# A change to a kernel

A Trainium2 kernel in raw Bass. Each change is traced through the code before it is run; then its result is given, and at the end why.

## The inputs

From the reference program:

~~~python
kernel_name = 'mk_decoder_preln_d4_seqx_r8_3357f6'
~~~

The reference program's inputs, by name, type and shape:

~~~text
x: float32 [8, 128, 128]
ctx_1024: float32 [8, 128, 128]
mask_BxSxS2_bf0: bool [8, 128, 128]
L0_attn_Wq: float32 [128, 1024]
L0_attn_Wkv: float32 [128, 64]
L0_attn_null_kv: float32 [64]
L0_attn_Wout: float32 [1024, 128]
L0_xattn_Wk: float32 [128, 128]
L0_xattn_bk: float32 [128]
L0_xattn_Wq: float32 [128, 128]
L0_xattn_bq: float32 [128]
L0_xattn_Wv: float32 [128, 128]
L0_xattn_bv: float32 [128]
L0_xattn_W1: float32 [128, 512]
L0_xattn_b1: float32 [512]
L0_xattn_W2: float32 [512, 128]
L0_xattn_b2: float32 [128]
L0_ffn_w_gate: float32 [512, 128]
L0_ffn_w_up: float32 [512, 128]
L0_ffn_w_down: float32 [128, 512]
L1_attn_in_proj_w: float32 [644, 128]
L1_attn_conv_w: float32 [384, 4]
L1_attn_conv_b: float32 [384]
L1_attn_init_states: float32 [4, 64, 64]
L1_attn_dt_bias: float32 [4]
L1_attn_A_log: float32 [4]
L1_attn_D: float32 [4]
L1_attn_norm_w: float32 [256]
L1_attn_out_proj_w: float32 [128, 256]
L1_xattn_wq_w: float32 [128, 128]
L1_xattn_wq_b: float32 [128]
L1_xattn_wk_w: float32 [128, 128]
L1_xattn_wk_b: float32 [128]
L1_xattn_wv_w: float32 [128, 128]
L1_xattn_wv_b: float32 [128]
L1_xattn_wo_w: float32 [128, 128]
L1_xattn_wo_b: float32 [128]
L1_ffn_router_scale: float32 [128]
L1_ffn_router_w: float32 [128, 8]
L1_ffn_gating_w: float32 [8, 2, 256, 128]
L1_ffn_linear_w: float32 [8, 256, 128]
L1_ffn_per_expert_scale: float32 [8]
L2_attn_Wq: float32 [128, 768]
L2_attn_Wk: float32 [128, 768]
L2_attn_Wv: float32 [128, 1536]
L2_attn_Wg: float32 [128, 1536]
L2_attn_Wo: float32 [1536, 128]
L2_attn_conv_q: float32 [768, 4]
L2_attn_conv_k: float32 [768, 4]
L2_attn_conv_v: float32 [1536, 4]
L2_attn_Wgk: float32 [128, 12]
L2_attn_Wb: float32 [128, 12]
L2_attn_b_b: float32 [12]
L2_attn_A_log: float32 [12]
L2_attn_dt_bias: float32 [12]
L2_attn_g_norm_weight: float32 [128]
L2_xattn_w_q: float32 [128, 128]
L2_xattn_b_q: float32 [128]
L2_xattn_w_k: float32 [128, 128]
L2_xattn_b_k: float32 [128]
L2_xattn_w_v: float32 [128, 128]
L2_xattn_b_v: float32 [128]
L2_xattn_w_o: float32 [128, 128]
L2_xattn_b_o: float32 [128]
L2_ffn_router_w: float32 [64, 128]
L2_ffn_correction_bias: float32 [64]
L2_ffn_up_w: float32 [64, 128, 64]
L2_ffn_down_w: float32 [64, 64, 128]
L2_ffn_shared_up_w: float32 [128, 256]
L2_ffn_shared_down_w: float32 [256, 128]
L3_attn_w_r: float32 [128, 128]
L3_attn_w_k: float32 [128, 128]
L3_attn_w_v: float32 [128, 128]
L3_attn_w_g: float32 [128, 128]
L3_attn_w_o: float32 [128, 128]
L3_attn_time_maa_k: float32 [128]
L3_attn_time_maa_v: float32 [128]
L3_attn_time_maa_r: float32 [128]
L3_attn_time_maa_g: float32 [128]
L3_attn_time_decay: float32 [16]
L3_attn_time_faaaa: float32 [16]
L3_attn_ln_g: float32 [128]
L3_attn_ln_b: float32 [128]
L3_xattn_Wq: float32 [128, 128]
L3_xattn_Wk: float32 [128, 128]
L3_xattn_Wv: float32 [128, 128]
L3_xattn_Wo: float32 [128, 128]
L3_ffn_W1: float32 [8, 128, 512]
L3_ffn_b1: float32 [8, 512]
L3_ffn_W2: float32 [8, 512, 128]
L3_ffn_b2: float32 [8, 128]
L3_ffn_Wr: float32 [128, 8]
L3_ffn_br: float32 [8]
~~~

## The kernel

This version passes the check below. Parts that the changes do not touch are left out, as marked.

~~~python
import numpy as np
import concourse.bass as bass
from concourse import mybir
F32 = mybir.dt.float32
BF16 = mybir.dt.bfloat16
U8 = mybir.dt.uint8
ALU = mybir.AluOpType
ACT = mybir.ActivationFunctionType
X = mybir.AxisListType.X
B, T, D = 8, 128, 128
H, HD = 16, 8
TOK = B * T
HALF = 512
# ... lines 14 to 21 left out
def pipeline(engine, step, per, lag, units=None):
# ... lines 23 to 55 left out
def bc(ap, axis, n):
    a = ap.unsqueeze(axis)
    shape = list(a.shape)
    shape[axis] = n
    return a.to_broadcast(shape)
def rows_of(ap, n):
    return ap.rearrange("p (a b) -> p a b", a=n)
def layer_norm(nc, g, st, loads, awaited):
    norm = Norm(nc, g, st, name="first_")
    with nc.Block() as block:
# ... lines 66 to 83 left out
        def _(act):
            for half in range(2):
                norm.keep(act, half, g.bank[half])
# ... lines 87 to 91 left out
def turn_context(nc, g, loads):
    with Stage(nc, "context") as st:
        ctx = st.sb("ctx", [T, B, D])
        loaded, turned = st.sem("loaded"), st.sem("turned")
        with nc.Block() as block:
# ... lines 97 to 113 left out
            def _(act):
                for half in range(2):
                    act.wait_ge(turned, half + 1)
                    nc.scalar.activation(g.ctxT[:, half * HALF:(half + 1) * HALF], g.bank[half][:], ACT.Copy)
            @block.vector
            def _(dve):
# ... lines 120 to 124 left out
                nc.vector.tensor_reduce(g.in_group[:], g.const["head"].rearrange("p (i r) -> p r i", r=4), X, ALU.add)
# ... lines 126 to 132 left out
class Norm:
    def __init__(self, nc, g, st, ahead=False, name="norm_"):
        self.nc, self.g = nc, g
        name = "ahead_" if ahead else name
        (self.var_ready, self.rstd_ready, self.h_ready, self.turned, self.hT_kept) = (
            st.sem(name + s) for s in ("var_ready", "rstd_ready", "h_ready", "turned", "hT_kept"))
        self.stats, self.moments, self.var, self.rstd, self.power = g.norm_scratch
        self.rooted, self.scaled, self.kept = 0, 0, 0
        if not ahead:
# ... lines 142 to 147 stand in the diff
            return
        for n in range(4 * half, 4 * half + 4):
            nc.vector.bn_stats(self.stats[:, n, :], g.x[:, n, :])
        dve.drain()
        for n in range(4 * half, 4 * half + 4):
            nc.vector.bn_aggr(self.moments[:, n, :], self.stats[:, n, :])
        dve.drain()
        b = slice(4 * half, 4 * half + 4)
        nc.vector.tensor_scalar(self.var[:, b], self.moments[:, b, 1], eps, None, ALU.add).then_inc(self.var_ready, 1)
    def invert(self, pool, half):
        if half < self.rooted:
            return
        b = slice(4 * half, 4 * half + 4)
        pool.wait_ge(self.var_ready, half + 1 - self.rooted)
        self.nc.gpsimd.tensor_tensor(self.rstd[:, b], self.var[:, b], self.power[:, b], ALU.pow).then_inc(self.rstd_ready, 1)
    def scale(self, dve, half):
        nc, g = self.nc, self.g
        if half < self.scaled:
            return
        if half >= self.rooted:
            dve.wait_ge(self.rstd_ready, half + 1 - self.rooted)
        for n in range(4 * half, 4 * half + 4):
            nc.vector.tensor_scalar(g.h[:, n, :], g.x[:, n, :], self.moments[:, n, 0:1], self.rstd[:, n:n + 1],
                                    ALU.subtract, ALU.mult).then_inc(self.h_ready, 1)
    def turn(self, pe, half, bank):
        if half < self.kept:
            return
        for j in range(4):
            if half >= self.scaled:
                pe.wait_ge(self.h_ready, 4 * (half - self.scaled) + j + 1)
            last = self.nc.tensor.transpose(bank[:, j * T:(j + 1) * T], self.g.h[:, 4 * half + j, :], self.g.ident)
        last.then_inc(self.turned, 1)
    def await_turned(self, engine, half):
        if half >= self.kept:
            engine.wait_ge(self.turned, half + 1 - self.kept)
    def keep(self, act, half, bank):
        if half < self.kept:
            return
        self.await_turned(act, half)
        self.nc.scalar.activation(self.g.hT[:, half * HALF:(half + 1) * HALF], bank[:], ACT.Copy).then_inc(self.hT_kept, 1)
    def await_kept(self, engine, half):
        if half >= self.kept:
            engine.wait_ge(self.hT_kept, half + 1 - self.kept)
def multi_query_attention(nc, g, w, st):
    NH, DH, Q = 16, 64, 4
    UNITS = B * NH // Q
    SCALE = DH ** -0.5
    W = T + 2
    norm, ahead = Norm(nc, g, st), Norm(nc, g, st, ahead=True)
    qT, kvT, kv = st.sb("qT", [128, NH // 2, TOK]), st.sb("kvT", [128, B, W]), st.sb("kv", [T, B, DH])
    causal, null_wide = st.sb("causal", [T, W], BF16), st.sb("null_wide", [128, T])
    top, shift, sums, inv = (st.sb(s, [T, 4, Q]) for s in ("top", "shift", "sums", "inv"))
    p, pT, oT = st.sb("p", [T, 4, Q, W]), st.sb("pT", [T, 3, Q * T]), st.sb("oT", [128, 4, 2 * T])
    (made, kept_act, kept_dve, null_ready, null_done, scored, shifted, exped, inverted, normed, turned, pT_kept_act,
     pT_kept_dve, mixed, oT_kept, projected, added) = (
        st.sem(s) for s in ("made", "kept_act", "kept_dve", "null_ready", "null_done", "scored", "shifted", "exped",
                            "inverted", "normed", "turned", "pT_kept_act", "pT_kept_dve", "mixed", "oT_kept",
                            "projected", "added"))
    bank = g.bank
# ... lines 207 to 223 left out
        j, half = (Q0.index(i), 0) if i in Q0 else (Q1.index(i), 1)
# ... lines 225 to 230 left out
    with nc.Block() as block:
# ... lines 232 to 235 left out
        def _(pool):
# ... lines 237 to 245 left out
            for m in range(UNITS):
                pool.wait_ge(inverted, m + 1)
                nc.gpsimd.tensor_tensor(p[:, m % 4, :, 0:T], p[:, m % 4, :, 0:T], bc(inv[:, m % 4, :], 2, T),
                                        ALU.mult).then_inc(normed, 1)
# ... lines 250 to 252 left out
        def _(pe):
            def make(i, lhsT, half):
                if i >= 4:
                    await_kept(pe, i - 4)
                nc.tensor.matmul(part(i)[:], lhsT, g.hT[:, half * HALF:(half + 1) * HALF], start=True, stop=True).then_inc(made, 1)
            def make_queries(i):
                j, half = (Q0.index(i), 0) if i in Q0 else (Q1.index(i), 1)
                make(i, w["wq"][:, j * 128:(j + 1) * 128], half)
            def make_values(i, half):
                await_kept(pe, i - 4)
                for j in range(4):
                    b = 4 * half + j
                    last = nc.tensor.matmul(part(i)[:, j * DH:(j + 1) * DH], g.hT[:, b * T:(b + 1) * T],
                                            w["wkv2"][:, 0:DH], start=True, stop=True)
                last.then_inc(made, 1)
            def scores(s):
# ... lines 269 to 279 left out
                if s >= 3:
                    pe.wait_ge(exped, s - 2)
# ... lines 282 to 290 left out
                last.then_inc(scored, 1)
            def turn(m):
                pe.wait_ge(normed, m + 1)
                if m >= 1:
                    await_pT(pe, m - 1)
                for i in range(Q):
                    last = nc.tensor.transpose(tps[:, i * T:(i + 1) * T], p[:, m % 4, i, 0:T], g.ident)
                last.then_inc(turned, 1)
            def mix(m):
                await_pT(pe, m)
                if m >= 1:
                    pe.wait_ge(oT_kept, m)
                if m >= 3:
                    pe.wait_ge(added, (m - 1) // 2)
# ... lines 305 to 308 left out
            def project(h):
                pe.wait_ge(oT_kept, min(2 * h + 3, UNITS))
                if h >= 1:
                    pe.wait_ge(added, h)
                for m in (2 * h, 2 * h + 1):
                    for j in range(2):
                        pair = 2 * (m % 4) + j
                        last = nc.tensor.matmul(out_bank, oT[:, m % 4, j * T:(j + 1) * T],
                                                w["wout"][:, pair * D:(pair + 1) * D],
                                                start=(m % 2 == 0 and j == 0), stop=(m % 2 == 1 and j == 1))
                last.then_inc(projected, 1)
# ... lines 320 to 344 left out
            for s in range(2, UNITS + 6):
# ... lines 346 to 353 left out
                if s == 32:
                    pe.wait_ge(exped, 30)
                    ahead.turn(pe, 0, bank[4])
        @block.scalar
        def _(act):
            def keep_hT(half):
                act.wait_ge(norm.turned, half + 1)
                nc.scalar.activation(g.hT[:, half * HALF:(half + 1) * HALF], part(3 * half)[:], ACT.Copy).then_inc(kept_act, 1)
            def keep_queries(i):
                act.wait_ge(made, MADE.index(i) + 1)
                nc.scalar.activation(queries(i), part(i)[:], ACT.Copy).then_inc(kept_act, 1)
            def weigh(s):
# ... lines 366 to 369 left out
                for a in range(2):
                    for j in range(2):
                        i = 2 * a + j
                        last = nc.scalar.activation(p[:, s % 4, i, 0:T + 1], bank[k + a][:, j * W:j * W + T + 1], ACT.Exp,
                                                    bias=shift[:, s % 4, i:i + 1], scale=SCALE,
                                                    accum_out=sums[:, s % 4, i:i + 1])
                last.then_inc(exped, 1)
# ... lines 377 to 401 left out
        def _(dve):
            def keep_keys(i, half):
                dve.wait_ge(made, MADE.index(i) + 1)
                nc.vector.tensor_copy(keys(half), rows_of(part(i)[:], 4)).then_inc(kept_dve, 1)
            def keep_queries(i):
                dve.wait_ge(made, MADE.index(i) + 1)
                nc.vector.tensor_copy(queries(i), part(i)[:]).then_inc(kept_dve, 1)
            def keep_values(i, half):
                dve.wait_ge(made, MADE.index(i) + 1)
                nc.vector.tensor_tensor(kv[:, 4 * half:4 * half + 4, :], rows_of(part(i)[:, 0:4 * DH], 4),
                                        bc(w["null_row"][:, 0:DH], 1, 4), ALU.subtract).then_inc(kept_dve, 1)
            def find_shift(s):
                dve.wait_ge(scored, s + 1)
                nc.vector.tensor_reduce(top[:, s % 4, :].rearrange("p (a j) -> p a j", a=2), both_banks(s), X, ALU.max)
                dve.drain()
                nc.vector.tensor_scalar(shift[:, s % 4, :], top[:, s % 4, :], -SCALE, None, ALU.mult).then_inc(shifted, 1)
            def invert(m):
                dve.wait_ge(exped, m + 1)
                nc.vector.reciprocal(inv[:, m % 4, :], sums[:, m % 4, :]).then_inc(inverted, 1)
# ... lines 421 to 425 left out
            def keep_mixed(m):
# ... lines 427 to 429 left out
                nc.vector.tensor_copy(oT[:, m % 4, :], oT_bank).then_inc(oT_kept, 1)
            def add(h):
                dve.wait_ge(projected, h + 1)
                nc.vector.tensor_tensor(g.x[:, h // 2, :], g.x[:, h // 2, :], out_bank, ALU.add).then_inc(added, 1)
            norm.take_moments(dve, 0)
            norm.take_moments(dve, 1)
            norm.scale(dve, 0)
            norm.scale(dve, 1)
            keep_keys(KV0, 0)
# ... lines 439 to 441 left out
            keep_queries(Q0[1])
            keep_queries(Q0[3])
            keep_values(VAL0, 0)
            find_shift(0)
            keep_queries(Q0[5])
            keep_queries(Q0[7])
            find_shift(1)
            invert(0)
            keep_keys(KV1, 1)
            keep_queries(Q1[1])
            keep_queries(Q1[3])
            invert(1)
            keep_queries(Q1[5])
            keep_queries(Q1[7])
            keep_values(VAL1, 1)
            for s in range(2, UNITS + 6):
# ... lines 458 to 463 left out
                if 2 <= s - 1 < UNITS:
                    invert(s - 1)
                if 0 <= s - 4 < UNITS:
                    keep_mixed(s - 4)
                if s == 24:
                    dve.drain()
                    ahead.take_moments(dve, 0)
                if s == 29:
                    dve.wait_ge(norm.turned, 2)
# ... lines 473 to 480 stand in the diff
    ks, values = st.sb("ks", [128, 4, TOK]), st.sb("values", [T, B, H, 4 * HD])
    shift, kT, minus = st.sb("shift", [128, 4]), st.sb("kT", [128, HALF]), st.sb("minus", [128, 4, T])
    slots = values[:].rearrange("p b (j s) (t d) -> p (b j) (s t) d", s=2, d=HD)[:, :, 0::5, :]
    counters = values[:].rearrange("p b (j s) d -> p (b j) (s d)", s=2)[:, :, 2 * HD::4 * HD + 1]
    qT, oT = st.sb("qT", [128, TOK]), st.sb("oT", [128, TOK])
# ... lines 486 to 503 stand in the diff
        return t[:, half * HALF:(half + 1) * HALF]
    with nc.Block() as block:
        @block.sync
        def _(sp):
            start_loads(sp, st.loads, [])
        @block.gpsimd
        def _(pool):
            if mask_source is not None:
                pool.wait_ge(g.mask_loaded, 16)
# ... lines 513 to 526 stand in the diff
            nc.gpsimd.memset(counters[:, 32:64, :], 1.0).then_inc(cleared, 1)
            pool.wait_ge(kT_kept, 1)
            nc.gpsimd.tensor_tensor(ks[:, :, HALF:TOK], bc(kT[:], 1, 4), bc(g.in_group[:], 2, HALF),
                                    ALU.mult).then_inc(k_kept_too, 1)
            if last_bias:
                pool.wait_ge(norm.h_ready, 4 * (2 - norm.scaled))
                nc.gpsimd.tensor_tensor(g.x[:], g.x[:], bc(w["bo"], 1, B), ALU.add).then_inc(biased, 1)
            if carries:
# ... lines 535 to 542 stand in the diff
                    b = 4 * half + j
                    last = nc.tensor.matmul(v_bank[half][:, j * D:(j + 1) * D], g.ctxT[:, b * T:(b + 1) * T], w["wv"],
                                            start=False, stop=True, skip_group_check=True)
# ... lines 546 to 557 stand in the diff
                if n >= 1:
                    pe.wait_ge(topT_kept, n)
                if n >= 3:
                    pe.wait_ge(raw_kept, n - 2)
                if n >= 4:
                    pe.wait_ge(oT_kept, n - 3)
                if mask is not None:
                    if n == 0 and mask_source is not None:
                        pe.wait_ge(mask_ready, 1)
                    for i in range(G):
                        nc.tensor.matmul(score[i][:], g.ident_bf[:], bc(mask(n), 1, 4), start=True, stop=False)
                for i in range(G):
                    rows = slice(32 * i, 32 * i + 32)
                    nc.tensor.matmul(score[i][:], qT[rows, n * T:(n + 1) * T], ks[rows, :, n * T:(n + 1) * T],
                                     start=mask is None, stop=True).then_inc(scored, 1)
            def flip_scores(n):
# ... lines 574 to 586 stand in the diff
                                         skip_group_check=True)
                for r in range(4):
                    for i in range(G):
                        rows = slice(32 * i, 32 * i + 32)
                        nc.tensor.matmul(flip[i][:, r * T:(r + 1) * T], ks[rows, r, n * T:(n + 1) * T],
                                         qT[rows, n * T:(n + 1) * T], start=(mask is None and r == 0), stop=False,
                                         skip_group_check=True)
                for r in range(4):
                    for i in range(G):
                        rows = slice(32 * i, 32 * i + 32)
                        last = nc.tensor.matmul(flip[i][:, r * T:(r + 1) * T], minus[rows, r, :], topT[rows, :],
# ... lines 598 to 600 left out
            def mix_values(n):
                pe.wait_ge(exped, G * (n + 1))
# ... lines 603 to 607 left out
                            h = 8 * R + 2 * j + s
                            last = nc.tensor.matmul(mix[32 * j:32 * j + 32, R * T:(R + 1) * T], values[:, n, h, :],
                                                    pT[:, n % 2, h, :], start=(s == 0), stop=(s == 1))
                last.then_inc(mixed, 1)
            def turn_out(n):
# ... lines 613 to 653 stand in the diff
                    scores(k)
                if 0 <= k - 1 < B:
# ... lines 656 to 679 stand in the diff
            def keep_values(half):
                act.wait_ge(cleared, half + 1)
                act.wait_ge(v_made, half + 1)
                nc.scalar.activation(slots[:, 32 * half:32 * half + 32], v_bank[half][:].rearrange("p (m s d) -> p m s d", s=2, d=HD),
                                     ACT.Copy).then_inc(v_kept, 1)
            def weigh(n, banks):
                if n >= 2:
                    act.wait_ge(mixed, n - 1)
                for i in banks:
                    act.wait_ge(flipped, G * n + i + 1)
                    nc.scalar.activation(pT[:, n % 2, 4 * i:4 * i + 4, :], rows_of(flip[i][:], 4), ACT.Exp,
                                         scale=scale).then_inc(exped, 1)
            def keep_out(n):
                act.wait_ge(o_turned, n + 1)
                nc.scalar.activation(oT[:, n * T:(n + 1) * T], o_bank, ACT.Copy).then_inc(oT_kept, 1)
            def keep_raw(n):
                act.wait_ge(mixed, n + 1)
# ... lines 697 to 728 stand in the diff
                for i in range(G):
                    dve.wait_ge(scored, G * n + i + 1)
                    nc.vector.tensor_reduce(top[:, 32 * i:32 * i + 32:HD], rows_of(score[i][:], 4), X,
                                            ALU.max).then_inc(topped, 1)
            def keep_top(n):
                dve.wait_ge(top_turned, n + 1)
                nc.vector.tensor_copy(topT[:], top_bank).then_inc(topT_kept, 1)
            def normalise(n):
# ... lines 737 to 740 left out
                nc.vector.tensor_tensor(o[:], heads[:, :, 0:2 * HD].rearrange("p m (s d) -> p m s d", s=2),
                                        bc(inv[:], 3, HD), ALU.mult).then_inc(normed, 1)
            def add(n):
                if n == 0 and last_bias:
# ... lines 745 to 769 stand in the diff
def cross_attention(nc, g, w, st):
    small_head_attention(nc, g, w, st, HD ** -0.5, g.ctxT, out_weight=w["wo"])
def masked_cross_attention(nc, g, w, st):
    mask = st.sb("mask", [T, B, T], BF16)
    small_head_attention(nc, g, w, st, HD ** -0.5, g.ctxT, lambda n: mask[:, n, :], (mask, g.mask8), out_weight=w["wo"])
def attention_with_mlp(nc, g, w, st):
    NJ = 4
    bank = g.bank
    oT, hid = small_head_attention(nc, g, w, st, 1.0, g.hT, lambda n: g.shifted_bf[:, 0, :])
    up, kept, down = st.sem("up"), st.sem("kept"), st.sem("down")
    ahead = Norm(nc, g, st, ahead=True)
    ternary = TernaryWeights(nc, g, st)
    with nc.Block() as block:
        @block.gpsimd
        def _(pool):
            ahead.invert(pool, 0)
        @block.tensor
        def _(pe):
            for m in range(2 * NJ):
                j, half = m % NJ, m // NJ
                if m >= 6:
                    pe.wait_ge(kept, m - 5)
                if m == 5:
                    ternary.average(pe, bank[7])
                nc.tensor.matmul(bank[m % 6][:], w["w1"][:, j * 128:(j + 1) * 128],
                                 oT[:, half * HALF:(half + 1) * HALF], start=True, stop=True).then_inc(up, 1)
            for b in range(B):
                if b % 4 == 0:
                    pe.wait_ge(kept, NJ * (b // 4 + 1))
# ... lines 799 to 807 left out
        def _(act):
            for m in range(2 * NJ):
                j, half = m % NJ, m // NJ
                act.wait_ge(up, m + 1)
                nc.scalar.activation(hid[:, j, half * HALF:(half + 1) * HALF], bank[m % 6][:], ACT.Gelu,
                                     bias=w["b1"][:, j:j + 1]).then_inc(kept, 1)
        @block.vector
        def _(dve):
            def add(half):
                b = slice(4 * half, 4 * half + 4)
                dve.wait_ge(down, half + 1)
                nc.vector.tensor_tensor(g.x[:, b, :], g.x[:, b, :], rows_of(bank[6 + half][:], 4), ALU.add)
# ... lines 820 to 825 left out
            ahead.take_moments(dve, 0)
            add(1)
    g.norm_rooted = 1
class TernaryWeights:
# ... lines 830 to 834 left out
    def sum_rows(self, dve):
# ... lines 836 to 840 left out
        nc.vector.tensor_scalar(rowsum[:], rowsum[:], 1.0 / (HALF * D), None, ALU.mult).then_inc(self.summed, 1)
# ... lines 842 to 857 left out
class SoftmaxRouter:
    E = 8
    def __init__(self, nc, g, w, st):
        self.nc, self.g, self.w = nc, g, w
        E = self.E
        self.combine = st.sb("combine", [T, B, E])
        self.logit, self.best, self.keep = st.sb("logit", [T, B, E]), st.sb("best", [T, B, 8]), st.sb("keep", [T, B, E])
        self.total, self.combT = st.sb("total", [T, B]), st.sb("combT", [E, TOK])
        self.made, self.centered, self.exped, self.routed, self.combine_turned, self.combT_kept, self.biases = (
            st.sem(s) for s in ("made", "centered", "exped", "routed", "combine_turned", "combT_kept", "biases"))
# ... lines 868 to 889 left out
    def scalar(self, act):
        act.wait_ge(self.centered, 1)
        self.nc.scalar.activation(self.logit[:], self.logit[:], ACT.Exp).then_inc(self.exped, 1)
    def keep_weights(self, act):
        act.wait_ge(self.combine_turned, 1)
        for half in range(2):
# ... lines 896 to 898 left out
    def vector(self, dve):
        nc, g, w, E = self.nc, self.g, self.w, self.E
        logit, best, keep, total = self.logit, self.best, self.keep, self.total
# ... lines 902 to 911 left out
        dve.wait_ge(self.exped, 1)
# ... lines 913 to 918 left out
        nc.vector.tensor_tensor(self.combine[:], keep[:], bc(total[:], 2, E), ALU.mult).then_inc(self.routed, 1)
    def add_biases(self, dve):
        dve.wait_ge(self.biases, 1)
        for half in range(2):
            b = slice(4 * half, 4 * half + 4)
            self.nc.vector.tensor_tensor(self.g.x[:, b, :], self.g.x[:, b, :], rows_of(self.g.bank[6 + half][:], 4), ALU.add)
class RenormedRouter:
    E = 8
    def __init__(self, nc, g, w, st):
        self.nc, self.g, self.w = nc, g, w
        E = self.E
# ... lines 930 to 932 left out
        self.logit, self.best, self.keep = st.sb("logit", [T, B, E]), st.sb("best", [T, B, 8]), st.sb("keep", [T, B, E])
        self.total, self.fix = st.sb("total", [T, B]), st.sb("fix", [T, B])
        self.power_set, self.squared, self.rms_ready, self.router_ready, self.made, self.centered, self.exped = (
            st.sem(s) for s in ("power_set", "squared", "rms_ready", "router_ready", "made", "centered", "exped"))
# ... lines 937 to 949 left out
    def scalar(self, act):
        act.wait_ge(self.centered, 1)
        self.nc.scalar.activation(self.logit[:], self.logit[:], ACT.Exp).then_inc(self.exped, 1)
# ... lines 953 to 963 left out
    def vector(self, dve):
        nc, g, w, E = self.nc, self.g, self.w, self.E
        logit, best, keep, total, fix = self.logit, self.best, self.keep, self.total, self.fix
# ... lines 967 to 977 left out
        dve.wait_ge(self.exped, 1)
# ... lines 979 to 991 left out
class GroupedRouter:
    E, G, SCALE = 64, 8, 2.5
    def __init__(self, nc, g, w, st):
        self.nc, self.g, self.w = nc, g, w
        E, G = self.E, self.G
        self.combine = st.sb("combine", [T, B, E])
        self.score, self.biased, self.chosen, self.rest = (st.sb(s, [T, B, E]) for s in ("score", "biased", "chosen", "rest"))
# ... lines 999 to 1019 left out
    def score_groups(self, dve, half):
        nc, G = self.nc, self.G
        score, biased, chosen, rest = (self.of(t, half) for t in (self.score, self.biased, self.chosen, self.rest))
# ... lines 1023 to 1038 left out
        nc, G = self.nc, self.G
# ... lines 1040 to 1055 left out
    def choose_experts(self, dve, half):
        nc = self.nc
        biased, rest, best = (self.of(t, half) for t in (self.biased, self.rest, self.best))
# ... lines 1059 to 1064 left out
    def weigh_experts(self, dve, half):
        nc = self.nc
        score, chosen, rest, combine = (self.of(t, half) for t in (self.score, self.chosen, self.rest, self.combine))
# ... lines 1068 to 1081 left out
def many_experts(nc, g, w, st):
    SHARED, TILES, AHEAD, BATCH, RING = 2, 32, 20, 4, 3
    PER_HALF = SHARED + TILES
    UNITS = 2 * PER_HALF
    norm, route = Norm(nc, g, st), GroupedRouter(nc, g, w, st)
    bank = g.bank
# ... lines 1088 to 1098 left out
        half, j = k // PER_HALF, k % PER_HALF
        return half, j < SHARED, (TILES + j if j < SHARED else j - SHARED)
    def weighed_before(k):
        half, j = k // PER_HALF, k % PER_HALF
# ... lines 1103 to 1250 left out
def gated_experts(nc, g, w, st):
    E, TILES = 8, 2
    norm, route = Norm(nc, g, st), RenormedRouter(nc, g, w, st)
    bank = g.bank
    act_out, aT = st.sb("act_out", [128, 2, TILES, HALF]), st.sb("aT", [128, 2, TILES, HALF])
    hidden, activated, gated, summed, added = (st.sem(s) for s in ("hidden", "activated", "gated", "summed", "added"))
# ... lines 1257 to 1260 left out
    with nc.Block() as block:
# ... lines 1262 to 1270 left out
        def _(pe):
# ... lines 1272 to 1280 left out
            def project_down(m):
                half, ex, u = unit(m)
                pe.wait_ge(gated, TILES * (m + 1))
                if m >= 2:
                    pe.wait_ge(added, m - 1)
# ... lines 1286 to 1348 left out
def wide_experts(nc, g, w, st):
    E, TILES = 8, 4
    norm, route = Norm(nc, g, st), SoftmaxRouter(nc, g, w, st)
    bank = g.bank
    rows, shift = st.sb("rows", [E * TILES, 128]), st.sb("shift", [128, E * TILES])
    aT = st.sb("aT", [128, 2, TILES, HALF])
    rows_loaded, rows_turned, shift_kept, hidden, activated, summed, added = (
# ... lines 1356 to 1361 left out
    with nc.Block() as block:
# ... lines 1363 to 1409 left out
        def _(act):
# ... lines 1411 to 1415 left out
            for m in range(UNITS):
# ... lines 1417 to 1421 left out
                for j in range(TILES):
                    act.wait_ge(hidden, TILES * m + j + 1)
                    nc.scalar.activation(aT[:, u, j, :], up[j][:], ACT.Gelu,
                                         bias=shift[:, TILES * ex + j:TILES * ex + j + 1]).then_inc(activated, 1)
# ... lines 1426 to 1449 left out
def ternary_ffn(nc, g, w, st):
    INNER, PAIRS = HALF, B // 2
    bank, wq, unit = g.bank, g.ternary_wq, g.ternary_unit
    norm, ahead = Norm(nc, g, st), Norm(nc, g, st, ahead=True)
# ... lines 1454 to 1460 left out
    quantised, h_turned, hqT_kept, hidden, silu_ready, prod_ready, inverted, scaled, rounded, prod_turned, prodT_kept, made, added = (
# ... lines 1462 to 1464 left out
    with nc.Block() as block:
# ... lines 1466 to 1474 left out
        def _(pe):
# ... lines 1476 to 1501 left out
            def project(q):
                for u in range(2):
                    pe.wait_ge(prodT_kept, 2 * q + u + 1)
                    if q >= 1:
                        pe.wait_ge(added, 2 * q + u - 1)
                    for j in range(4):
                        last = nc.tensor.matmul(out[u][:, 0:D], prodT[:, u, j, :], wq[:, 2, j * D:(j + 1) * D],
                                                start=(j == 0), stop=(j == 3))
                    last.then_inc(made, 1)
# ... lines 1511 to 1531 left out
            def scale(q):
                act.wait_ge(inverted, q + 1)
                if q >= 1:
                    act.wait_ge(rounded, q)
                for u in range(2):
                    n = 2 * q + u
                    last = nc.scalar.activation(prodf[:, u, :], prod[:, q % 2, u, :], ACT.Copy, scale=inv2[:, n:n + 1])
                last.then_inc(scaled, 1)
# ... lines 1540 to 1593 left out
            def add(q):
                for n in (2 * q, 2 * q + 1):
                    dve.wait_ge(made, n + 1)
                    nc.vector.scalar_tensor_tensor(g.x[:, n, :], out[n % 2][:, 0:D], out_scale[:, n:n + 1], g.x[:, n, :],
                                                   ALU.mult, ALU.add).then_inc(added, 1)
# ... lines 1599 to 1620 left out
def time_mix(nc, g, w, st):
    bank = g.bank
    QUARTERS, PAIR, GROUP = B // 2, 2 * T, 4
    norm, ahead = Norm(nc, g, st), Norm(nc, g, st, ahead=True)
    hTp = st.sb("hTp", [D, B, T + 1])
    one_minus = st.sb("one_minus", [D, 4])
    own, earlier = st.sb("own", [D, 4, D]), st.sb("earlier", [D, 4, D])
    kT, gateT = st.sb("kT", [D, TOK]), st.sb("gateT", [D, TOK])
# ... lines 1629 to 1643 left out
     var_ready, rstd_ready, rstd_turned, rstdT_kept, spread, scaled, gated, made, added) = (st.sem(x) for x in names)
    R, K, V, G = range(4)
    turn_bank, r_bank, k_bank, v_bank, g_bank = bank[0:2], (bank[2], bank[7]), (bank[3], bank[6]), (bank[4], bank[7]), bank[6:8]
    score, y_bank, c_bank, small_bank, last_bank = bank[0:4], bank[4], bank[5], bank[6], (bank[7], *bank[0:3])
# ... lines 1648 to 1653 left out
    with nc.Block() as block:
# ... lines 1655 to 1687 left out
        def _(pe):
# ... lines 1689 to 1754 left out
            def project(q):
                pe.wait_ge(gated, q + 1)
                for i in range(2):
                    last = nc.tensor.matmul(last_bank[q][:, PAIR + i * D:PAIR + (i + 1) * D], z[:, q % 2, i * T:(i + 1) * T], w["w_o"],
                                            start=True, stop=True)
                last.then_inc(made, 1)
# ... lines 1761 to 1813 left out
        def _(act):
# ... lines 1815 to 1829 left out
            def keep_values(half):
                act.wait_ge(cleared, half + 1)
                act.wait_ge(v_made, half + 1)
                nc.scalar.activation(slots[:, 4 * half:4 * half + 4].rearrange("p b j s d -> p (b j) s d"),
                                     v_bank[half][:].rearrange("p (m s d) -> p m s d", s=4, d=HD), ACT.Copy).then_inc(v_kept, 1)
# ... lines 1835 to 1927 left out
            def scale(q):
                dve.wait_ge(spread, q + 1)
                if q >= 2:
                    dve.wait_ge(made, q - 1)
                nc.vector.scalar_tensor_tensor(z[:, q % 2, :], last_bank[q][:, 0:PAIR], ln_cols[:, 0:1], cT[:, q % 2, :],
                                               ALU.mult, ALU.mult).then_inc(scaled, 1)
                dve.drain()
                dve.wait_ge(g_kept, q // 2 + 1)
                nc.vector.scalar_tensor_tensor(z[:, q % 2, :], z[:, q % 2, :], ln_cols[:, 1:2], gateT[:, q * PAIR:(q + 1) * PAIR],
                                               ALU.add, ALU.mult).then_inc(gated, 1)
            def add(q):
                dve.wait_ge(made, q + 1)
                b = slice(2 * q, 2 * q + 2)
                nc.vector.tensor_tensor(g.x[:, b, :], g.x[:, b, :], rows_of(last_bank[q][:, PAIR:2 * PAIR], 2),
                                        ALU.add).then_inc(added, 1)
# ... lines 1943 to 1976 left out
    g.norm_scaled, g.norm_kept = 1, 0
# ... lines 1978 to 1989 left out
def state_space(nc, g, w, st):
    norm = Norm(nc, g, st)
    NH, DH, DS, TAPS = 4, 64, 64, 4
    DI = NH * DH
    bank = g.bank
# ... lines 1995 to 2102 left out
    staged, exponents, prods, decay_ready, pairs, summed, y_made, rms_ready, y_ready, y_turned, yT_kept, made, added = (
# ... lines 2104 to 2229 left out
def delta_rule(nc, g, w, st):
    norm, ahead = Norm(nc, g, st), Norm(nc, g, st, ahead=True)
    NH, DK, DV, TAPS, G, NB = 12, 64, 128, 4, 4, 32
    GROUPS = NH // G
    ORDER = (2, 3, 0, 1, 4, 5, 6, 7)
    FIRST = (2, 3, 4, 0, 1, 5, 6, 7)
    bank, banks = g.bank, g.banks
    TILES = [M for M in range(8 * GROUPS) if M < 8 or M % 8 < 4]
# ... lines 2238 to 2282 left out
     var_ready, rstd_ready, gated, o_turned, yT_kept, out_made, added) = (st.sem(x) for x in names)
# ... lines 2284 to 2330 left out
    with nc.Block() as block:
# ... lines 2332 to 2387 left out
                last = nc.gpsimd.tensor_copy(pick[:, i, 2 * i:2 * i + 2], g.const["half"])
# ... lines 2389 to 2416 left out
        def _(pe):
            def project(M):
                hg, m = M // 8, M % 8
                if M == 0:
                    norm.await_kept(pe, 0)
                if hg == 0:
                    if m >= 3:
                        tile_read(pe, M - 3)
                elif m < 2:
                    pe.wait_ge(p_ready, B * hg)
                else:
                    tile_read(pe, M - 2)
                for half in range(2):
                    if M == 0 and half == 1:
                        norm.await_kept(pe, 1)
                    last = nc.tensor.matmul(bank[pair_at(M) + half], weights_of(M)[0], g.hT[:, half * HALF:(half + 1) * HALF],
                                            start=True, stop=True)
                last.then_inc(proj, 1)
# ... lines 2435 to 3067 left out
    g.norm_scaled, g.norm_kept = 1, 1
# ... lines 3069 to 3079 left out
    g.banks = nc.alloc_psum_tensor("banks", [128, 8, HALF], F32)
    g.bank = [g.banks[:, n, :] for n in range(8)]
# ... lines 3082 to 3087 left out
    g.in_group, g.ones_slots = sb("in_group", [128, 4], F32), sb("ones_slots", [T, 4, 32], F32)
# ... lines 3089 to 3094 left out
    g.norm_rooted, g.norm_scaled, g.norm_kept = 0, 0, 0
# ... lines 3096 to 3106 left out
        elif name in ("L2_attn", "L3_ffn"):
            tile = g.region_b[:, 0:cols]
        elif name in first_b:
            at = sum(layouts[n][1] for n in first_b[:first_b.index(name)])
            tile = g.region_b[:, at:at + cols]
        elif name in last_c:
            at = sum(layouts[n][1] for n in last_c[:last_c.index(name)])
            tile = g.region_c[:, at:at + cols]
        elif name in first_c:
# ... lines 3116 to 3187 left out
def attention_pieces(weights, biases=None):
# ... lines 3189 to 3192 left out
    bq, bk, bv, bo = biases
    return pieces + [("bq", column(bq)), ("bk", column(bk)), ("bv", every_row(bv)), ("bo", every_row(bo))]
def state_space_pieces(i):
    w_in, conv_w, conv_b = i["L1_attn_in_proj_w"], i["L1_attn_conv_w"], i["L1_attn_conv_b"]
    parts = ((0, 128), (128, 256), (256, 320), (320, 384))
    taps, shift = np.zeros((128, 4, 4), np.float32), np.zeros((128, 4), np.float32)
# ... lines 3199 to 3272 left out
~~~

## The check

Each version is built for the chip and then run in the instruction-level simulator with its race detector on. The run must end, and the outputs must be finite and agree with the reference within bounds. A version can fail by a data race, a semaphore race, a deadlock, NaN or inf, wrong values, a read of memory that it has not written, or a refusal by the build. The simulator fills memory that was never written with NaN and refuses most reads of bytes that still belong to an earlier tile.

## Change 1, to the kernel above

~~~diff
--- before.py
+++ after.py
@@ -142,6 +142,9 @@
             self.scaled, self.kept = g.norm_scaled, g.norm_kept
             self.rooted = max(g.norm_rooted, self.scaled)
             g.norm_rooted, g.norm_scaled, g.norm_kept = 0, 0, 0
+    @staticmethod
+    def is_kept(g):
+        return g.norm_kept == 1
     def take_moments(self, dve, half, eps=1e-5):
         nc, g = self.nc, self.g
         if half < self.rooted:
@@ -473,8 +476,10 @@
                     ahead.scale(dve, 0)
     g.norm_scaled, g.norm_kept = 1, 1
 def small_head_attention(nc, g, w, st, scale, keys_from, mask=None, mask_source=None, out_weight=None):
-    LAST = B + 3
+    LAST = B + 4
     G = 4
+    split = Norm.is_kept(g)
+    FIRST = HALF // 2 if split else HALF
     carries = out_weight is not None
     norm = Norm(nc, g, st)
     ahead = Norm(nc, g, st, ahead=True) if carries else None
@@ -486,18 +491,19 @@
     top, topT = st.sb("top", [T, 128]), st.sb("topT", [128, T])
     pT, raw = st.sb("pT", [T, 2, H, T]), st.sb("raw", [128, 2, T])
     inv, o = st.sb("inv", [T, H // 2, 2]), st.sb("o", [T, H // 2, 2, HD])
-    (cleared, shift_ready, minus_ready, mask_ready, q_made, q_kept, k_made, k_kept, k_kept_too,
+    (cleared, shift_ready, minus_ready, mask_ready, q_made, q_kept, k_made, k_made_too, k_kept, k_kept_by_dve, k_kept_too,
      kT_kept, v_made, v_kept, biased, scored, topped, top_turned, topT_kept, flipped, exped, mixed, raw_kept, turned,
      normed, o_turned, oT_kept, projected, added) = (
         st.sem(s) for s in ("cleared", "shift_ready", "minus_ready", "mask_ready", "q_made",
-                            "q_kept", "k_made", "k_kept", "k_kept_too", "kT_kept", "v_made", "v_kept", "biased", "scored",
+                            "q_kept", "k_made", "k_made_too", "k_kept", "k_kept_by_dve", "k_kept_too", "kT_kept", "v_made", "v_kept", "biased", "scored",
                             "topped", "top_turned", "topT_kept", "flipped", "exped", "mixed", "raw_kept", "turned",
                             "normed", "o_turned", "oT_kept", "projected", "added"))
     bank = g.bank
     score, flip = bank[0:4], bank[4:8]
+    k_bank_too = bank[3]
     mix, o_bank, top_bank = bank[0], bank[1][:, 0:T], bank[3][:, 0:T]
     turned_bank, out_bank = bank[4], bank[5][:, 0:D]
-    hT_bank, q_bank, k_bank, v_bank = (bank[0], bank[4]), (bank[2], bank[5]), (bank[1], bank[6]), (bank[3], bank[7])
+    hT_bank, q_bank, k_bank, v_bank = (bank[0], bank[4]), (bank[2], bank[7]), (bank[1], bank[6]), (bank[7], bank[5])
     keys_here = keys_from is g.hT
     last_bias = "bo" in w.places and out_weight is not None
     def half_of(t, half):
@@ -513,14 +519,14 @@
                 nc.gpsimd.tensor_scalar(mask_source[0][:], mask_source[1][:], NEG, None, ALU.mult).then_inc(mask_ready, 1)
             pool.wait_ge(w.loaded, 16)
             nc.gpsimd.tensor_tensor(shift[:], g.in_group[:], w["bk"].to_broadcast([128, 4]), ALU.mult).then_inc(shift_ready, 1)
+            norm.invert(pool, 0)
+            nc.gpsimd.memset(top[:], 0.0)
+            nc.gpsimd.tensor_scalar(minus[:], bc(g.in_group[:], 2, T), -1.0, None, ALU.mult).then_inc(minus_ready, 1)
+            norm.invert(pool, 1)
             for b in range(4):
                 nc.gpsimd.memset(values[:, b, :, :], 0.0)
-            nc.gpsimd.memset(top[:], 0.0)
-            nc.gpsimd.tensor_scalar(minus[:], bc(g.in_group[:], 2, T), -1.0, None, ALU.mult).then_inc(minus_ready, 1)
             pool.drain()
             nc.gpsimd.memset(counters[:, 0:32, :], 1.0).then_inc(cleared, 1)
-            norm.invert(pool, 0)
-            norm.invert(pool, 1)
             for b in range(4, B):
                 nc.gpsimd.memset(values[:, b, :, :], 0.0)
             pool.drain()
@@ -535,8 +541,13 @@
                 ahead.invert(pool, 0)
         @block.tensor
         def _(pe):
-            def make_keys(half):
-                nc.tensor.matmul(k_bank[half][:], w["wk"], half_of(keys_from, half), start=True, stop=True).then_inc(k_made, 1)
+            def make_first_keys():
+                nc.tensor.matmul(k_bank[0][:, 0:FIRST], w["wk"], keys_from[:, 0:FIRST], start=True, stop=True).then_inc(k_made, 1)
+                if split:
+                    nc.tensor.matmul(k_bank_too[:, 0:HALF - FIRST], w["wk"], keys_from[:, FIRST:HALF],
+                                     start=True, stop=True).then_inc(k_made_too, 1)
+            def make_more_keys():
+                nc.tensor.matmul(k_bank[1][:], w["wk"], half_of(keys_from, 1), start=True, stop=True).then_inc(k_made, 1)
             def make_values(half):
                 nc.tensor.matmul(v_bank[half][:], g.ident, bc(w["bv"], 1, 4), start=True, stop=False, skip_group_check=True)
                 for j in range(4):
@@ -546,12 +557,15 @@
                 last.then_inc(v_made, 1)
             def make_queries(half):
                 norm.await_kept(pe, half)
+                if half == 1:
+                    pe.wait_ge(v_kept, 1)
                 nc.tensor.matmul(q_bank[half][:], w["wq"], half_of(g.hT, half), start=True, stop=True).then_inc(q_made, 1)
             def scores(n):
                 if n == 0:
                     pe.wait_ge(q_kept, 1)
                     pe.wait_ge(k_kept, 4)
-                    pe.wait_ge(v_kept, 1)
+                if n == 0 and split:
+                    pe.wait_ge(k_kept_by_dve, 4)
                 if n == 4:
                     pe.wait_ge(q_kept, 2)
                     pe.wait_ge(k_kept_too, 1)
@@ -574,13 +588,15 @@
                 pe.wait_ge(topT_kept, n + 1)
                 if n == 0:
                     pe.wait_ge(v_kept, 2)
+                    pe.wait_ge(kT_kept, 1)
+                    pe.wait_ge(q_kept, 2)
                     pe.wait_ge(minus_ready, 1)
                 if n >= 1:
                     pe.wait_ge(exped, G * n)
                 if n >= 2:
                     pe.wait_ge(normed, n - 1)
-                if n >= 3 and out_weight is not None:
-                    pe.wait_ge(added, n - 2)
+                if n >= 4 and out_weight is not None:
+                    pe.wait_ge(added, n - 3)
                 if mask is not None:
                     for i in range(G):
                         nc.tensor.matmul(flip[i][:], mask(n), bc(g.ident_bf[:], 1, 4), start=True, stop=False,
@@ -613,41 +629,50 @@
                 pe.wait_ge(normed, n + 1)
                 if n + 3 < B:
                     pe.wait_ge(topped, G * (n + 3) + 2)
+                if n >= 1:
+                    pe.wait_ge(oT_kept, n)
                 nc.tensor.transpose(o_bank, o[:].rearrange("p m s d -> p (m s d)"), g.ident).then_inc(o_turned, 1)
             def turn_top(n):
                 pe.wait_ge(topped, G * (n + 1))
                 nc.tensor.transpose(top_bank, top[:], g.ident).then_inc(top_turned, 1)
             def project(n):
                 pe.wait_ge(oT_kept, n + 1)
-                if n + 2 < B:
-                    pe.wait_ge(exped, G * (n + 2) + 2)
+                if n + 3 < B:
+                    pe.wait_ge(exped, G * (n + 3) + 2)
+                if n >= 1:
+                    pe.wait_ge(added, n)
                 nc.tensor.matmul(out_bank, oT[:, n * T:(n + 1) * T], out_weight, start=True, stop=True).then_inc(projected, 1)
             def turn_mixed(n):
                 pe.wait_ge(raw_kept, n + 1)
                 if n + 1 < B:
                     pe.wait_ge(exped, G * (n + 1) + 1)
+                if n >= 1:
+                    pe.wait_ge(normed, n)
                 for R in range(2):
                     last = nc.tensor.transpose(turned_bank[:, R * T:(R + 1) * T], raw[:, R, :], g.ident)
                 last.then_inc(turned, 1)
             pe.wait_ge(w.loaded, 16)
             if norm.kept:
                 make_queries(0)
+                make_first_keys()
+            elif keys_here:
+                norm.turn(pe, 0, hT_bank[0])
+                make_queries(0)
+                make_first_keys()
+            else:
+                make_first_keys()
+            make_values(0)
             if not keys_here:
-                make_keys(0)
-            if norm.scaled and not norm.kept:
+                make_more_keys()
+            make_values(1)
+            if not norm.kept and not keys_here:
                 norm.turn(pe, 0, hT_bank[0])
-            make_values(0)
-            if not norm.scaled:
-                norm.turn(pe, 0, hT_bank[0])
-            if not norm.kept:
                 make_queries(0)
-            if keys_here:
-                make_keys(0)
             scores(0)
             norm.turn(pe, 1, hT_bank[1])
             make_queries(1)
-            make_keys(1)
-            make_values(1)
+            if keys_here:
+                make_more_keys()
             turn_top(0)
             for k in range(1, LAST):
                 if k < B:
@@ -656,24 +681,27 @@
                     flip_scores(k - 1)
                 if 0 <= k - 2 < B:
                     mix_values(k - 2)
+                if k < B:
+                    turn_top(k)
                 if 0 <= k - 3 < B:
                     turn_out(k - 3)
-                if k < B:
-                    turn_top(k)
-                if 0 <= k - 3 < B and out_weight is not None:
-                    project(k - 3)
+                if carries and k == B + 2:
+                    ahead.turn(pe, 0, score[2])
+                if 0 <= k - 4 < B and out_weight is not None:
+                    project(k - 4)
                 if 0 <= k - 2 < B:
                     turn_mixed(k - 2)
-                if carries and k == B:
-                    ahead.turn(pe, 0, score[2])
         @block.scalar
         def _(act):
             def keep_keys():
                 act.wait_ge(shift_ready, 1)
                 act.wait_ge(k_made, 1)
                 for r in range(4):
-                    nc.scalar.activation(ks[:, r, 0:HALF], k_bank[0][:], ACT.Identity, bias=shift[:, r:r + 1],
+                    nc.scalar.activation(ks[:, r, 0:FIRST], k_bank[0][:, 0:FIRST], ACT.Identity, bias=shift[:, r:r + 1],
                                          scale=g.in_group[:, r:r + 1]).then_inc(k_kept, 1)
+            def keep_more_keys():
+                act.wait_ge(k_made, 2)
+                nc.scalar.activation(kT[:], k_bank[1][:], ACT.Identity, bias=w["bk"]).then_inc(kT_kept, 1)
             def keep_queries(half):
                 act.wait_ge(q_made, half + 1)
                 nc.scalar.activation(half_of(qT, half), q_bank[half][:], ACT.Identity, bias=w["bq"]).then_inc(q_kept, 1)
@@ -697,32 +725,40 @@
                 nc.scalar.activation(raw[:], rows_of(mix[:, 0:2 * T], 2), ACT.Copy).then_inc(raw_kept, 1)
             if norm.kept:
                 keep_queries(0)
+            elif keys_here:
+                norm.keep(act, 0, hT_bank[0])
+                keep_queries(0)
+            keep_keys()
+            if not norm.kept and not keys_here:
+                norm.keep(act, 0, hT_bank[0])
+                keep_queries(0)
+            keep_values(0)
             if not keys_here:
-                keep_keys()
-            norm.keep(act, 0, hT_bank[0])
-            if not norm.kept:
-                keep_queries(0)
-            if keys_here:
-                keep_keys()
-            keep_values(0)
+                keep_more_keys()
+            keep_values(1)
             norm.keep(act, 1, hT_bank[1])
             keep_queries(1)
-            act.wait_ge(k_made, 2)
-            nc.scalar.activation(kT[:], k_bank[1][:], ACT.Identity, bias=w["bk"]).then_inc(kT_kept, 1)
-            keep_values(1)
+            if keys_here:
+                keep_more_keys()
             for k in range(1, LAST):
                 if 0 <= k - 1 < B:
                     weigh(k - 1, (0, 1))
+                if 0 <= k - 2 < B:
+                    keep_raw(k - 2)
                 if 0 <= k - 3 < B:
                     keep_out(k - 3)
-                if 0 <= k - 2 < B:
-                    keep_raw(k - 2)
                 if 0 <= k - 1 < B:
                     weigh(k - 1, (2, 3))
-                if carries and k == B:
+                if carries and k == B + 2:
                     ahead.keep(act, 0, score[2])
         @block.vector
         def _(dve):
+            def keep_keys():
+                dve.wait_ge(shift_ready, 1)
+                dve.wait_ge(k_made_too, 1)
+                for r in range(4):
+                    nc.vector.tensor_scalar(ks[:, r, FIRST:HALF], k_bank_too[:, 0:HALF - FIRST], g.in_group[:, r:r + 1], shift[:, r:r + 1],
+                                            ALU.mult, ALU.add).then_inc(k_kept_by_dve, 1)
             def find_top(n):
                 if n >= 1:
                     dve.wait_ge(top_turned, n)
@@ -745,25 +781,27 @@
                     dve.wait_ge(biased, 1)
                 dve.wait_ge(projected, n + 1)
                 nc.vector.tensor_tensor(g.x[:, n, :], g.x[:, n, :], out_bank, ALU.add).then_inc(added, 1)
+            if split:
+                keep_keys()
             norm.take_moments(dve, 0)
             norm.take_moments(dve, 1)
             norm.scale(dve, 0)
             norm.scale(dve, 1)
             dve.wait_ge(minus_ready, 1)
             for k in range(LAST):
+                if carries and k == 8:
+                    dve.drain()
+                    ahead.take_moments(dve, 0)
+                if carries and k == 9:
+                    norm.await_turned(dve, 1)
+                    ahead.scale(dve, 0)
                 if k < B:
                     find_top(k)
                     keep_top(k)
-                if 0 <= k - 3 < B and out_weight is not None:
-                    add(k - 3)
+                if 0 <= k - 4 < B and out_weight is not None:
+                    add(k - 4)
                 if 0 <= k - 2 < B:
                     normalise(k - 2)
-                if carries and k == 7:
-                    dve.drain()
-                    ahead.take_moments(dve, 0)
-                if carries and k == 8:
-                    norm.await_turned(dve, 1)
-                    ahead.scale(dve, 0)
     if carries:
         g.norm_scaled, g.norm_kept = 1, 1
     return oT, ks
~~~

### Trace

1. The diff, in order.
 - `Norm.is_kept`; `split`, `FIRST` (256 or 512), and `LAST` 11 to 12.
 - Semaphores `k_made_too` and `k_kept_by_dve`. `k_bank_too` is bank 3, `q_bank` (2, 7), `v_bank` (7, 5).
 - Pool: `norm.invert` and the `top`/`minus` work go before the `values` memsets.
 - PE prologue: key helpers, `make_queries(1)` waits `v_kept`, waits of `scores(0)` and `flip_scores(0)` change, `added` threshold moves by one.
 - `turn_out`, `project`, `turn_mixed` gain waits; the prologue and loop are reordered; `project` and `add` move to k-4; the `ahead` turn to k = 10.
 - ACT: `FIRST` columns, `keep_more_keys`, reordered prologue, `keep_raw` before `keep_out`, `ahead.keep` at k = 10.
 - DVE: `keep_keys`, `add(k - 4)`, `ahead` moments and scale at the top of k = 8 and 9.

2. `split = Norm.is_kept(g)` stands before `Norm(nc, g, st)`, whose constructor zeroes `g.norm_kept`. So split equals `norm.kept == 1`. The semaphore tuple and its string list agree position by position: `k_made, k_made_too, k_kept, k_kept_by_dve, k_kept_too`. No name is crossed.

3. Are the split keys complete and correct? PE puts columns 0:256 in bank 1 and 256:512 in bank 3. ACT writes `ks[:, r, 0:256]` as `scale*in+bias` with `in_group` and `shift`. DVE writes `ks[:, r, 256:512]` with MULT then ADD on the same two columns, waiting `shift_ready` and `k_made_too`. PSUM input, SBUF output and two fp32 pointer scalars suit the Vector engine. `scores(0)` waits `k_kept` 4 and `k_kept_by_dve` 4, covering columns for n = 0 to 3; n = 4 still waits `k_kept_too`. Values and coverage agree.

4. Banks in the prologue, kept case: queries 2, keys 1 and 3, values 7, more keys 6, values 5. `scores(0)` overwrites 0 to 3. Bank 1 is freed by `k_kept` 4, bank 2 by `q_kept` 1, bank 3 by `k_kept_by_dve` 4, bank 0 is unused. In the other cases bank 0 held the turned h, freed by `await_kept(pe, 0)` in `make_queries(0)`. The dropped `v_kept` 1 wait guarded old bank 3, which no longer holds values.

5. `make_queries(1)` writes bank 7 over values half 0; the new `pe.wait_ge(v_kept, 1)` orders that. `flip_scores(0)` writes 4 to 7. Bank 4 is freed by `await_kept(pe, 1)`, bank 5 by `v_kept` 2, bank 6 by `kT_kept` 1, bank 7 by `q_kept` 2. Every bank has its line.

6. Could the prologue lock? Pool now waits `var_ready` before clearing `values`. DVE reaches the moments after `keep_keys`, which needs only `shift_ready`, issued earlier on Pool, and the first key matmuls, which need loads and the kept hT. `make_values` reads `g.ctxT`, so needs no hT. ACT's `keep_values` waits `cleared`, which Pool gives before `pool.wait_ge(kT_kept, 1)`. With keys from hT, ACT gives `kT_kept` last, after `cleared` 2. In the unkept cross case ACT's `norm.keep` 0 waits a turn that PE issues after matmuls without ACT waits. No cycle.

7. Did the `top` memset lose an ordering? It still precedes `minus` on Pool, and DVE still waits `minus_ready` before the loop. The `pool.drain()` before the counters still follows the first four `values` memsets, so the ones are not overwritten by late zeros.

8. Loop at k = 5 on PE: scores(5), flip(4), mix(3), top(5), out(2), project(1), mixed(3).
 - scores(5): `topT_kept` 5, `raw_kept` 3 (mix(2), trip 4), `oT_kept` 2 (out(1), trip 4).
 - flip(4): `normed` 3 covers turned_bank of mixed(2); `added` 1 covers project(0) of trip 4, so the new threshold fits.
 - project(1): `oT_kept` 2 from trip 4; `exped` 4*4+2 = 18 is flip[1] of weigh(4), first in ACT's trip 5; `added` 1.
 - mixed(3): `raw_kept` 4, `exped` 17, `normed` 3.
 
 All producers are in trip 4 or earlier in trip 5 on their engines.

9. Does ACT's new order lock? `keep_raw(3)` waits `mixed` 4 from mix(3), whose printed wait is `exped` 16, from ACT's trip 4. `keep_out(2)` waits out(2), which needs `normed` 3 from DVE trip 4 and `topped` 22. Then `weigh(4, (2, 3))`. Nothing before those on PE needs the second pair. It closes. Lines 603 to 607 are partly left out and unchanged.

10. Moving `turn_top` ahead of `turn_out` removes an order that `keep_top(k)` gave DVE. Can `normalise(3)` overwrite `o` while out(2) reads it? The turned bank it consumes is filled by mixed(3), issued after out(2); the Trainium skill states on its TensorE page that matmuls start and complete in program order, and transposes are matmuls there. A wait for `turned` 4 implies out(2) is done. The wait itself lies in left-out lines 737 to 740, unchanged. Likewise `keep_raw(3)` overwrites `raw` after `mixed` 4, behind mixed(2)'s read.

11. Last trips. At k = 9 flips have ended; project(5) has no `exped` wait, but mix(7) ahead of it waits `exped` 32, so bank 5 is read out. project(7) falls at k = 11 within `range(1, 12)`, with `oT_kept` 8 from ACT trip 10 and `added` 7 from add(6) in DVE trip 10. add(7) is in trip 11. out(5) at k = 8 lacks the `topped` wait, but turn_top(7) had waited `topped` 32.

12. Ahead norm: before trip 8's add, adds 0 to 3 are done, and `dve.drain()` precedes the moments of blocks 0 to 3. `ahead.scale` in trip 9 waits `norm.turned` and Pool's rstd, then rewrites h 0 to 3. `ahead.turn` at k = 10 uses bank 2, whose last reader is find_top(7), before `h_ready` on DVE and before turn_top(7)'s wait on PE. ACT's `ahead.keep` at k = 10 follows `keep_out(7)`, fed by out(7), which PE issues before the turn. hT half 0 has no later reader in this block. `ahead.turn` waits nothing from project(6).

13. Accumulation flags: each values group opens with `start=True` over the whole bank and runs through before another group uses bank 7 or 5, so the bank-wide clear the Trainium skill's PSUM page describes destroys nothing.

14. No fault was found. The riskiest new access is the half-1 query matmul into bank 7, closed by `pe.wait_ge(v_kept, 1)` before and `pe.wait_ge(q_kept, 2)` after. Residual risk sits in the unseen waits of `normalise` and `mix_values`. The forecast is a pass.

Verdict before the run: it passes the check (chance of passing: 90 in 100).

### Result

The version passed the check. It also gave the right result on a Trainium2 chip.

## Why change 1 passed

A near version failed with a data race:

~~~text
PsumBankConflict: PSUM bank conflict (core 0): PE WRITE(banks) and the earlier Activation READ(banks) both use PSUM bank 1, partitions 0-31, and nothing orders them: the earlier instruction is Activation instruction #214 and engine PE is only synchronized with Activation instructions through #213.
Prior Instruction I-2478 : ACT Activation wait:S[L0_xattn_o_turned]>=7 out=[dt.float32@L0_xattn_oT_set+768:[[1024, 128], [1, 128]]] in=[dt.float32@banks_set+512:[[4096, 128], [1, 128]], 0, 1, 0] func=ActivationFunctionType.Copy  update:S[L0_xattn_oT_kept]++1
[cut]
~~~

From that version to this one:

~~~diff
--- before.py
+++ after.py
@@ -630,4 +630,6 @@
                 if n + 3 < B:
                     pe.wait_ge(topped, G * (n + 3) + 2)
+                if n >= 1:
+                    pe.wait_ge(oT_kept, n)
                 nc.tensor.transpose(o_bank, o[:].rearrange("p m s d -> p (m s d)"), g.ident).then_inc(o_turned, 1)
             def turn_top(n):
@@ -638,4 +640,6 @@
                 if n + 3 < B:
                     pe.wait_ge(exped, G * (n + 3) + 2)
+                if n >= 1:
+                    pe.wait_ge(added, n)
                 nc.tensor.matmul(out_bank, oT[:, n * T:(n + 1) * T], out_weight, start=True, stop=True).then_inc(projected, 1)
             def turn_mixed(n):
@@ -643,4 +647,6 @@
                 if n + 1 < B:
                     pe.wait_ge(exped, G * (n + 1) + 1)
+                if n >= 1:
+                    pe.wait_ge(normed, n)
                 for R in range(2):
                     last = nc.tensor.transpose(turned_bank[:, R * T:(R + 1) * T], raw[:, R, :], g.ident)
~~~

The easiest place to break is the tail, where `o_bank` (bank 1) is rewritten. While `scores` runs, its `pe.wait_ge(oT_kept, n - 3)` covers `turn_out` of that trip; this ends at k = 7. At k = 8 and 9, `mix_values` waits `exped` 28 and 32, which on ACT's queue follow `keep_out(4)` and `keep_out(5)`, so `turn_out(5)` and `turn_out(6)` are still covered.

At k = 10 nothing covers `turn_out(7)`. Where `out_weight` is given, `project(6)`, which waits `oT_kept` 7, is issued after it. The turned/raw chain reaches only `keep_raw(7)`, which ACT now issues just before `keep_out(6)`.

The near version fails there. The ACT read waits `o_turned` 7 and writes oT at +768, so it is `keep_out(6)`, instruction #214; PE is ordered only through #213, likely `keep_raw(7)`. The PE write is likely `turn_out(7)`. The added `if n >= 1: pe.wait_ge(oT_kept, n)` makes it wait `oT_kept` 7, the increment of that very read. The deciding rule is the message's: two engines on one bank and quadrant need an order; the Trainium skill's PSUM page agrees. Before the change, ACT issued `keep_out(6)` ahead of `keep_raw(7)`, so the `raw_kept` 8 that `turn_mixed(7)` waited in the trip before `turn_out(7)` covered that read. The near version on a chip: not run.

The trace in hindsight. The forecast was right. Steps 4 and 5 closed the moved banks soundly, but the tail decided this case, and step 11 followed it only for `project`, `add` and the `topped` wait of out(5). It never asked what orders `turn_out(7)` after `keep_out(6)`, and step 14 named bank 7 as the riskiest access instead. Step 1 merely listed that `turn_out` gains a wait. Step 9 passed over lines 603 to 607, and step 10 rested on the left-out waits of `normalise`; the pass supports both without printing them.

To carry over. When a consumer is moved a trip later in a software pipeline, check in the last trips, where the front stages no longer issue their waits, which wait still orders each PSUM bank's next write after its last read.
